# A change to a kernel

A Trainium2 kernel in Tile for eight cores. Each change is traced through the code before it is run; then its result is given, and at the end why.

## The inputs

From the reference program:

~~~python
kernel_name = 'mk_sandwich_d1_jaxref_r4_96e569'
~~~

The reference program's inputs, by name, type and shape, before any split over the cores:

~~~text
L0_attn_hidden_states: bfloat16 [16, 512, 512]
L0_attn_Wq: bfloat16 [512, 512]
L0_attn_bq: bfloat16 [512]
L0_attn_Wk: bfloat16 [512, 512]
L0_attn_bk: bfloat16 [512]
L0_attn_Wv: bfloat16 [512, 512]
L0_attn_bv: bfloat16 [512]
L0_attn_Wo: bfloat16 [512, 512]
L0_attn_bo: bfloat16 [512]
L0_ffn_gate_w: bfloat16 [1408, 512]
L0_ffn_up_w: bfloat16 [1408, 512]
L0_ffn_down_w: bfloat16 [512, 1408]
L0_ffn_gate_s: bfloat16 [1408]
L0_ffn_up_s: bfloat16 [1408]
L0_ffn_down_s: bfloat16 [512]
~~~

## The kernel

This version passes the check below.

~~~python
import numpy as np
import ml_dtypes
import concourse.bass as bass
from concourse import mybir
BF = mybir.dt.bfloat16
F32 = mybir.dt.float32
ACT = mybir.ActivationFunctionType
OP = mybir.AluOpType
P = 128
EPS = 1e-5
def input_shard_spec():
    eight = ("core_a", "core_b", "hbm")
    return {
        "L0_attn_hidden_states": (eight, None, None),
        "L0_attn_Wo": (eight, None),
        "L0_ffn_gate_w": ("core_a", ("core_b", "hbm")),
        "L0_ffn_up_w": ("core_a", ("core_b", "hbm")),
        "L0_ffn_gate_s": ("core_a",),
        "L0_ffn_up_s": ("core_a",),
        "L0_ffn_down_w": (eight, None),
        "L0_ffn_down_s": (eight,),
    }
def rope_tables():
    dim, T = 16, 512
    theta = 10000.0 ** (-np.arange(0, dim, 2, dtype=np.float64) / dim)
    t = np.arange(T)
    temporal = np.floor((t // 144) * 0.5)
    ang = (t + temporal)[None, :] * theta[:, None]
    d = np.arange(P) % 8
    return np.cos(ang)[d], np.sin(ang)[d]
INF = float("inf")
class Plan:
    def __init__(self):
        self.t = {"pe": 0.0, "act": 0.0, "dve": 0.0, "pool": 0.0}
        self.ready = {}
        self.freed = {}
        self.size = {}
        self.count = {}
    def run(self, eng, ns, *deps):
        self.t[eng] = max([self.t[eng], *deps]) + ns
        return self.t[eng] + 100
    def ring(self, name, size):
        self.size[name], self.count[name], self.freed[name] = size, 0, {}
    def avail(self, name, n=1):
        k = self.count[name] + n - 1 - self.size[name]
        return 0.0 if k < 0 else max(self.freed[name].get(j, INF) for j in range(max(0, k - n + 1), k + 1))
    def take(self, name):
        self.count[name] += 1
        return self.count[name] - 1
    def free(self, name, k, t):
        self.freed[name][k] = t
    def at(self, *keys):
        return max(self.ready.get(k, INF) for k in keys)
def trace_streams(plan, streams):
    live = []
    for g in streams:
        r = next(g, None)
        if r is not None:
            live.append([g, r])
    while live:
        best, best_t = None, INF
        now = plan.t["pe"]
        for s in live:
            when, ring = s[1]
            t = when()
            for r in ring:
                t = max(t, plan.avail(r))
            t = max(t, now)
            if t < best_t:
                best, best_t = s, t
            if t <= now + 60:
                break
        assert best is not None, "no stream can go on"
        r = next(best[0], None)
        if r is None:
            live.remove(best)
        else:
            best[1] = r
def kernel(tc, ins, outs):
    nc = tc.nc
    bf = ml_dtypes.bfloat16
    x_in = ins["L0_attn_hidden_states"]
    out = outs[0]
    cosv, sinv = rope_tables()
    rot = np.zeros((P, P))
    for h in range(8):
        for d in range(8):
            rot[h * 16 + d, h * 16 + d + 8] = -1.0
            rot[h * 16 + d + 8, h * 16 + d] = 1.0
    even = ((np.arange(P) // 16) % 2 == 0).astype(np.float64)
    consts = np.concatenate([np.eye(P), rot.T, np.stack([even, 1 - even], axis=1), cosv, sinv], axis=1).astype(bf)
    c_dram = nc.inline_tensor(consts, name="k_consts")
    plan = Plan()
    run, ready, at = plan.run, plan.ready, plan.at
    COL = 0.53
    with (
        tc.tile_pool(name="const", bufs=1) as cp,
        tc.tile_pool(name="work", bufs=2) as wp,
        tc.tile_pool(name="psc", bufs=2, space=bass.MemoryType.PSUM, reuse_waits="tile") as psc,
        tc.tile_pool(name="pav", bufs=1, space=bass.MemoryType.PSUM, reuse_waits="tile") as pav,
        tc.tile_pool(name="pfl", bufs=3, space=bass.MemoryType.PSUM, reuse_waits="tile") as pfl,
    ):
        cst = cp.tile([P, 1282], BF, name="cst")
        nc.scalar.dma_start(out=cst[:, 0:258], in_=c_dram[:, 0:258])
        ident, rmat, mskb = cst[:, 0:128], cst[:, 128:256], cst[:, 256:258]
        cos, sin = cst[:, 258:770], cst[:, 770:1282]
        x = cp.tile([P, 8, 512], BF, name="x")
        for h in range(2):
            nc.sync.dma_start(out=x[:, 2 * h:2 * h + 2, :], in_=x_in[0, h * 256:(h + 1) * 256, :].rearrange("(a p) c -> p a c", p=P))
        big = cp.tile([P, 8, 1024], BF, name="rawbig", tag="eo", bufs=2)
        wall = big[:].rearrange("p a b -> p (a b)")
        wraw = {}
        for k, (n, eng) in enumerate((("Wq", nc.scalar), ("Wk", nc.sync), ("Wv", nc.scalar))):
            wraw[n] = wall[:, k * 2048:(k + 1) * 2048].rearrange("p (a c) -> p a c", a=4)
            eng.dma_start(out=wraw[n], in_=ins["L0_attn_" + n].rearrange("(a p) c -> p a c", p=P))
        bqk = cp.tile([P, 2, 4], BF, name="bqk")
        for i, n in enumerate(("bq", "bk")):
            nc.gpsimd.dma_start(out=bqk[:, i, :], in_=ins["L0_attn_" + n].rearrange("(a p) -> p a", p=P))
        nc.sync.dma_start(out=cst[:, 258:1282], in_=c_dram[:, 258:1282])
        bvb = cp.tile([P, 512], BF, name="bvb")
        nc.sync.dma_start(out=bvb[:], in_=ins["L0_attn_bv"].rearrange("(a c) -> a c", a=1).broadcast_to([P, 512]))
        vaug = cp.tile([P, 8, 32, 32], BF, name="vaug")
        neghalf = cp.tile([P, 8], F32, name="neghalf")
        nc.vector.memset(neghalf[:], -0.5)
        nc.vector.memset(vaug[:, 0:4, :, 16:32], 1.0)
        big2 = cp.tile([P, 8, 1024], BF, name="rawbig2", tag="eo", bufs=2)
        wall2 = big2[:].rearrange("p a b -> p (a b)")
        WC = 2368
        mine = wall2[:, 0:WC]
        graw = wall2[:, 2368:2368 + 1536].rearrange("p (i a c) -> p i a c", i=2, a=6)
        draw = wall2[0:64, 3904:3904 + 1408]
        oraw = wall2[0:64, 5312:5312 + 512]
        gsc = cp.tile([P, 2, 6], BF, name="gsc")
        dsc = cp.tile([64, 1], BF, name="dsc")
        for i, n in enumerate(("gate", "up")):
            w = ins[f"L0_ffn_{n}_w"]
            s = ins[f"L0_ffn_{n}_s"]
            nc.sync.dma_start(out=graw[:, i, 0:5, :], in_=w[0:640, :].rearrange("(a p) c -> p a c", p=P))
            nc.gpsimd.dma_start(out=graw[0:64, i, 5, :], in_=w[640:704, :])
            nc.gpsimd.dma_start(out=gsc[:, i, 0:5], in_=s[0:640].rearrange("(a p) -> p a", p=P))
            nc.gpsimd.dma_start(out=gsc[0:64, i, 5:6], in_=s[640:704].rearrange("(p a) -> p a", a=1))
        nc.sync.dma_start(out=x[:, 4:8, :], in_=x_in[1].rearrange("(a p) c -> p a c", p=P))
        nc.sync.dma_start(out=oraw, in_=ins["L0_attn_Wo"][:, :])
        for lo, hi, at_ in ((0, 640, 0), (704, 1344, 640), (640, 704, 1280), (1344, 1408, 1344)):
            nc.sync.dma_start(out=draw[:, at_:at_ + hi - lo], in_=ins["L0_ffn_down_w"][:, lo:hi])
        nc.gpsimd.dma_start(out=dsc[:], in_=ins["L0_ffn_down_s"].rearrange("(p a) -> p a", a=1))
        bob = cp.tile([P, 512], BF, name="bob")
        nc.sync.dma_start(out=bob[:], in_=ins["L0_attn_bo"].rearrange("(a c) -> a c", a=1).broadcast_to([P, 512]))
        bqkf = cp.tile([P, 2, 4], F32, name="bqkf")
        msk = cp.tile([P, 2], F32, name="msk")
        wT = {n: cp.tile([P, 4, 512], BF, name="T" + n) for n in ("Wv", "Wq", "Wk")}
        hT = [cp.tile([P, 4, 512], BF, name=f"hT{b}") for b in range(2)]
        qr = [cp.tile([P, 4, 512], BF, name=f"qr{b}") for b in range(2)]
        kr = [[cp.tile([P, 4, 512], BF, name=f"kr{b}{e}") for e in range(2)] for b in range(2)]
        every = cp.tile([P, 8, WC], BF, name="every")
        ev = every[:].rearrange("p (a c) f -> p a c f", a=2)
        x1 = cp.tile([P, 8, 512], BF, name="x1")
        plan.ring("sc", 2)
        plan.ring("av", 1)
        plan.ring("fl", 3)
        plan.ring("pt", 6)
        for n, size in (("h1", 2), ("ln", 3), ("dn", 2), ("qk", 2), ("OT", 2), ("h2", 2), ("hd", 2), ("o", 2)):
            plan.ring(n, size)
        plan.t.update(pe=0, act=3000, dve=2500, pool=9000)
        for k, v in (("x", (3500, 4200)), ("xb", (15000, 15000))):
            ready[k] = v
        ready.update(Wq=5200, Wk=6200, Wv=7200, tab=10000, ffnw=17000)
        def fill(shape, dt):
            return pfl.tile(shape, dt, name="fl", tag="fl"), plan.take("fl")
        def copy(eng, dst, src):
            (nc.vector.tensor_copy if eng == "dve" else nc.scalar.copy)(dst, src)
        def when(*keys):
            return lambda: at(*keys)
        def norm(src, dst, src_t, then, kind, bufs):
            mv = wp.tile([P, 2], F32, name="mv", tag="mv" + kind, bufs=bufs)
            st = wp.tile([P, 6], F32, name="st", tag="st" + kind, bufs=bufs)
            r = wp.tile([P, 1], F32, name="rstd", tag="rstd" + kind, bufs=bufs)
            nc.vector.bn_stats(st[:], src)
            nc.vector.bn_aggr(mv[:], st[:])
            nc.gpsimd.tensor_scalar(r[:], mv[:, 1:2], EPS, None, OP.add)
            nc.gpsimd.tensor_tensor(r[:], r[:], neghalf[:, 0:1], OP.pow)
            t = run("pool", 500, run("dve", 720, src_t))
            yield (lambda: t), ()
            nc.vector.tensor_scalar(dst, src, mv[:, 0:1], r[:, 0:1], OP.subtract, OP.mult)
            then.append(run("dve", 300, t))
        def consts_in():
            yield (lambda: 5000), ()
            nc.vector.tensor_copy(msk[:], mskb)
            nc.vector.tensor_copy(bqkf[:], bqk[:])
            run("dve", 200)
            yield (lambda: 20000), ()
            nc.gpsimd.memset(vaug[:, 4:8, :, 16:32], 1.0)
            run("pool", 2500)
        def wprep(n):
            yield when(n), ("sc",)
            ps = psc.tile([P, 4, 512], BF, name="sc", tag="sc")
            k = plan.take("sc")
            for c2 in range(2):
                for cb in range(2):
                    for ob in range(4):
                        nc.tensor.transpose(ps[:, c2 * 2 + cb, ob * P:(ob + 1) * P], wraw[n][:, ob, (c2 * 2 + cb) * P:(c2 * 2 + cb + 1) * P], ident)
                t = run("pe", 1024 * COL * 1.5)
                eng = "act" if c2 == 0 else "dve"
                copy(eng, wT[n][:, c2 * 2:c2 * 2 + 2, :], ps[:, c2 * 2:c2 * 2 + 2, :])
                te = run(eng, 700, t)
                if c2 == 0:
                    yield (lambda: 0), ()
            ready["T" + n] = te
            plan.free("sc", k, te)
        def ln1(b, tb):
            src_t = (lambda: ready["x"][tb // 2]) if b == 0 else (lambda: ready["xb"][0])
            yield src_t, ("h1",)
            kh = plan.take("h1")
            h = wp.tile([P, 512], BF, name="h1", tag="h1")
            got = []
            yield from norm(x[:, b * 4 + tb, :], h[:], src_t(), got, "h1", 2)
            yield (lambda: got[0]), ("fl",)
            ps, k = fill([P, 4, P], BF)
            for cb in range(4):
                nc.tensor.transpose(ps[:, cb, :], h[:, cb * P:(cb + 1) * P], ident)
            t = run("pe", 512 * COL)
            plan.free("h1", kh, t)
            eng = "act" if tb % 2 else "dve"
            copy(eng, hT[b][:, :, tb * P:(tb + 1) * P], ps[:])
            te = run(eng, 450 if eng == "act" else 331, t)
            ready["hT", b, tb] = te
            plan.free("fl", k, te)
        def vproj(b, tb):
            yield when("TWv", ("hT", b, tb)), ("fl",)
            ps, k = fill([P, 512], F32)
            for cb in range(4):
                nc.tensor.matmul(ps[:], hT[b][:, cb, tb * P:(tb + 1) * P], wT["Wv"][:, cb, :], start=cb == 0, stop=cb == 3)
            t = run("pe", 2048 * COL)
            nc.vector.tensor_tensor(vaug[:, b * 4 + tb, :, 0:16], ps[:].rearrange("p (h d) -> p h d", d=16),
                                    bvb[:].rearrange("p (h d) -> p h d", d=16), OP.add)
            te = run("dve", 650, t)
            ready["v", b, tb] = te
            plan.free("fl", k, te)
        def qkproj(b, ob, i):
            n = ("Wq", "Wk")[i]
            yield when("T" + n, *[("hT", b, tb) for tb in range(4)]), ("fl", "qk")
            kq = plan.take("qk")
            ps, k = fill([P, 512], F32)
            for cb in range(4):
                nc.tensor.matmul(ps[:], wT[n][:, cb, ob * P:(ob + 1) * P], hT[b][:, cb, :], start=cb == 0, stop=cb == 3)
            t = run("pe", 2048 * COL)
            raw = wp.tile([P, 512], BF, name="qkraw", tag="qkraw")
            nc.scalar.activation(raw[:], ps[:], ACT.Identity, bias=bqkf[:, i, ob:ob + 1])
            te = run("act", 570, t)
            plan.free("fl", k, te)
            t1 = wp.tile([P, 512], BF, name="t1", tag="t1")
            nc.gpsimd.tensor_tensor(t1[:], raw[:], cos, OP.mult)
            t1t = run("pool", 1107, te)
            yield (lambda: te), ("fl",)
            rp, k = fill([P, 512], F32)
            nc.tensor.matmul(rp[:], rmat, raw[:], start=True, stop=True)
            t = run("pe", 512 * COL)
            t2 = wp.tile([P, 512], BF, name="t2", tag="t2")
            nc.vector.tensor_tensor(t2[:], rp[:], sin, OP.mult)
            plan.free("fl", k, run("dve", 600, t))
            yield (lambda: t1t), ()
            if i == 0:
                nc.vector.tensor_tensor(qr[b][:, ob, :], t1[:], t2[:], OP.add)
                ready["q", b, ob] = t = run("dve", 335, t1t)
            else:
                nc.vector.tensor_tensor(t1[:], t1[:], t2[:], OP.add)
                for e in range(2):
                    nc.vector.tensor_scalar(kr[b][e][:, ob, :], t1[:], msk[:, e:e + 1], None, OP.mult)
                ready["k", b, ob] = t = run("dve", 900, t1t)
            plan.free("qk", kq, t)
        def share_weights():
            yield when("ffnw"), ("fl",)
            ps, k = fill([P, 1024], BF)
            for g in range(4):
                nc.tensor.transpose(ps[:, g * 64:(g + 1) * 64], oraw[:, g * P:(g + 1) * P], ident[0:64, 0:64])
            t = run("pe", 256 * COL)
            nc.vector.tensor_copy(mine[:, 2112:2368], ps[:, 0:256])
            plan.free("fl", k, run("dve", 200, t))
            for i in range(2):
                for lo, hi, pn in ((0, 5, P), (5, 6, 64)):
                    g = graw[0:pn, i, lo:hi, :]
                    s = gsc[0:pn, i, lo:hi].unsqueeze(2).broadcast_to([pn, hi - lo, P])
                    if i == 0:
                        nc.vector.tensor_tensor(g, g, s, OP.mult)
                    else:
                        nc.vector.scalar_tensor_tensor(g, g, 0.5, s, OP.mult, OP.mult)
                    td = run("dve", 450 if lo == 0 else 150)
                yield (lambda: td), ("fl",)
                ps, k = fill([P, 1024], BF)
                for j in range(6):
                    pn = P if j < 5 else 64
                    nc.tensor.transpose(ps[:, j * P:j * P + pn], graw[0:pn, i, j, :], ident[0:pn, 0:pn])
                t = run("pe", 704 * COL)
                nc.vector.tensor_copy(mine[:, i * 704:(i + 1) * 704], ps[:, 0:704])
                plan.free("fl", k, run("dve", 450, t))
            nc.vector.tensor_scalar(draw, draw, dsc[:, 0:1], None, OP.mult)
            td = run("dve", 700)
            yield (lambda: td), ("fl",)
            ps, k = fill([P, 1024], BF)
            for j in range(11):
                nc.tensor.transpose(ps[:, j * 64:(j + 1) * 64], draw[:, j * P:(j + 1) * P], ident[0:64, 0:64])
            t = run("pe", 704 * COL)
            nc.vector.tensor_copy(mine[:, 1408:2112], ps[:, 0:704])
            t = run("dve", 450, t)
            plan.free("fl", k, t)
            with tc.collective(replica_groups=[list(range(8))], shared_outs=[every[:]], sems=1) as cc:
                inc = cc.remote_dma_broadcast_einops(every[:], mine, remote_sem=cc.sems[0], repeat="R p f -> S p R f")
                cc.wait_inc(cc.sems[0], inc, acquire=[every[:]])
            ready["every"] = run("pool", 1000, t) + 22000
        def gu_mm(ps, i, blk, h2):
            o = i * 704
            for cb in range(4):
                if blk < 10:
                    nc.tensor.matmul(ps, ev[:, blk // 5, cb, o + (blk % 5) * P:o + (blk % 5) * P + P], h2[:, cb, :],
                                     start=cb == 0, stop=cb == 3)
                else:
                    for a in range(2):
                        nc.tensor.matmul(ps[64 * a:64 * a + 64], ev[:, a, cb, o + 640:o + 704], h2[:, cb, :],
                                         start=cb == 0, stop=cb == 3, tile_position=(0, 64 * a), skip_group_check=True)
        OT, h2s, hds, os_ = {}, {}, {}, {}
        kOT, kh2, khd, ko = {}, {}, {}, {}
        def post_attn(b, c, qb):
            tb = b * 4 + c * 2 + qb
            yield when("every", *[("OT", b, c, g) for g in range(4)]), (("fl", "ln", "h2") if qb == 0 else ("fl", "ln"))
            ps, k = fill([P, 512], F32)
            kl = plan.take("ln")
            if qb == 0:
                kh2[b, c] = plan.take("h2")
                h2s[b, c] = wp.tile([P, 4, 256], BF, name="h2T", tag="h2T")
            for g in range(4):
                nc.tensor.matmul(ps[:], OT[b, c][:, g, qb * P:(qb + 1) * P], every[:, :, 2112 + g * 64:2112 + (g + 1) * 64],
                                 start=g == 0, stop=g == 3)
            t = run("pe", 2048 * COL)
            if qb == 1:
                plan.free("OT", kOT[b, c], t)
            y = wp.tile([P, 512], BF, name="y", tag="ln", bufs=3)
            nc.vector.tensor_tensor(y[:], ps[:], bob[:], OP.add)
            t = run("dve", 600, t)
            plan.free("fl", k, t)
            got = []
            yield from norm(y[:], y[:], t, got, "ln", 3)
            nc.vector.tensor_tensor(x1[:, tb, :], y[:], x[:, tb, :], OP.add)
            t = run("dve", 335)
            got = []
            yield from norm(x1[:, tb, :], y[:], t, got, "l2", 3)
            yield (lambda: got[0]), ("fl",)
            ps, k = fill([P, 4, P], BF)
            for cb in range(4):
                nc.tensor.transpose(ps[:, cb, :], y[:, cb * P:(cb + 1) * P], ident)
            t = run("pe", 512 * COL)
            plan.free("ln", kl, t)
            copy("act", h2s[b, c][:, :, qb * P:(qb + 1) * P], ps[:])
            te = run("act", 450, t)
            plan.free("fl", k, te)
            ready["h2", b, c, qb] = te
        def gateup(b, c):
            yield when(("h2", b, c, 0), ("h2", b, c, 1)), ("hd",)
            khd[b, c] = plan.take("hd")
            h2 = h2s[b, c]
            hd = hds[b, c] = wp.tile([P, 11, 256], BF, name="hd", tag="hd")
            for blk in range(11):
                yield (lambda: 0), ("fl",)
                ps, k = fill([P, 2, 256], F32)
                for i in range(2):
                    gu_mm(ps[:, i, :], i, blk, h2)
                t = run("pe", 2048 * COL)
                th = wp.tile([P, 256], BF, name="th", tag="th", bufs=3)
                nc.scalar.activation(th[:], ps[:, 0, :], ACT.Tanh, scale=0.5)
                a = wp.tile([P, 256], BF, name="a", tag="a")
                nc.vector.scalar_tensor_tensor(a[:], th[:], 1.0, ps[:, 0, :], OP.add, OP.mult)
                nc.vector.tensor_tensor(hd[:, blk, :], a[:], ps[:, 1, :], OP.mult)
                t = run("dve", 680, run("act", 270, t))
                plan.free("fl", k, t)
            ready["hd", b, c] = t
            plan.free("h2", kh2[b, c], t)
        def down(b, c, qb):
            yield when(("hd", b, c)), (("fl", "dn", "o") if qb == 0 else ("fl", "dn"))
            kd = plan.take("dn")
            if qb == 0:
                ko[b, c] = plan.take("o")
                os_[b, c] = wp.tile([P, 2, 512], BF, name="o", tag="o")
            tb = b * 4 + c * 2 + qb
            hd = hds[b, c]
            ps, k = fill([P, 512], F32)
            for lo, hi in ((0, 4), (4, 8), (8, 11)):
                for blk in range(lo, hi):
                    nc.tensor.matmul(ps[:], hd[:, blk, qb * P:(qb + 1) * P], every[:, :, 1408 + blk * 64:1408 + (blk + 1) * 64],
                                     start=blk == 0, stop=blk == 10)
                t = run("pe", 512 * (hi - lo) * COL)
                if hi < 11:
                    yield (lambda: 0), ()
            if qb == 1:
                plan.free("hd", khd[b, c], t)
            y = wp.tile([P, 512], BF, name="y2", tag="dn")
            nc.scalar.copy(y[:], ps[:])
            t = run("act", 478, t)
            plan.free("fl", k, t)
            o = os_[b, c]
            got = []
            yield from norm(y[:], y[:], t, got, "dn", 2)
            nc.vector.tensor_tensor(o[:, qb, :], y[:], x1[:, tb, :], OP.add)
            ready["o", b, c, qb] = t = run("dve", 335)
            plan.free("dn", kd, t)
        def send(b, c):
            yield when(("o", b, c, 0), ("o", b, c, 1)), ()
            o = os_[b, c]
            eo = cp.tile([P, 8, 1024], BF, name="eo", tag="eo", bufs=2)
            with tc.collective(replica_groups=[list(range(8))], shared_outs=[eo[:]], sems=1) as cc:
                inc = cc.remote_dma_broadcast_einops(eo[:], o[:].rearrange("p q h -> p (q h)"), remote_sem=cc.sems[0], repeat="R p f -> S p R f")
                cc.wait_inc(cc.sems[0], inc, acquire=[eo[:]])
            ov = out.rearrange("(r b) (c q p) h -> b c q p r h", b=2, c=2, q=2, p=P)
            for qb in range(2):
                nc.sync.dma_start(out=ov[b, c, qb], in_=eo[:, :, qb * 512:(qb + 1) * 512])
            plan.free("o", ko[b, c], plan.t["pe"] + 8000)
        steps = [(b, c, g, kb) for b in range(2) for c in range(2) for g in range(4) for kb in range(2 * (c + 1))]
        queue = []
        def scores():
            for b, c, g, kb in steps:
                q0 = c * 256
                qs = max(q0, kb * P)
                w = q0 + 256 - qs
                pts = []
                for half in range(2):
                    yield (lambda: max(at(("q", b, g), ("k", b, g)), plan.avail("pt"))), ("sc",)
                    sc = psc.tile([P, 2, 2, 256], F32, name="sc", tag="sc")
                    k = plan.take("sc")
                    for e in range(2):
                        for r in range(2):
                            rg = half * 2 + r
                            sl = slice(32 * rg, 32 * rg + 32)
                            nc.tensor.matmul(sc[:, r, e, 0:w], kr[b][e][sl, g, kb * P:(kb + 1) * P],
                                             qr[b][sl, g, qs:qs + w], start=e == 0, stop=True, skip_group_check=True)
                    t = run("pe", 260 * w / 256)
                    pt = wp.tile([P, 2, 2, 256], BF, name="pt", tag="pt", bufs=6)
                    kp = plan.take("pt")
                    nc.scalar.activation(pt[:, :, :, 0:w], sc[:, :, :, 0:w], ACT.Exp, scale=0.25)
                    t = run("act", 904 if w == 256 else 478, t)
                    plan.free("sc", k, t)
                    if kb * P >= q0:
                        nc.gpsimd.affine_select(pt[:, :, :, 0:P], pt[:, :, :, 0:P], [[0, 2], [0, 2], [1, P]], OP.is_ge, 0.0,
                                                base=0, channel_multiplier=-1)
                        t = run("pool", 558, t)
                    pts.append((pt, kp, t))
                queue.append(pts)
        def weigh():
            for n, (b, c, g, kb) in enumerate(steps):
                q0 = c * 256
                qs = max(q0, kb * P)
                w = q0 + 256 - qs
                nkb = 2 * (c + 1)
                yield (lambda: max(at(("v", b, kb)), max(p[2] for p in queue[n])) if len(queue) > n else INF), (("av", "OT") if g == 0 else ("av",)) if kb == 0 else ()
                pts = queue[n]
                if kb == 0:
                    av = pav.tile([P, 2, 256], F32, name="av", tag="av")
                    ka = plan.take("av")
                for e in range(2):
                    for cg in range(4):
                        nc.tensor.matmul(av[32 * cg:32 * cg + 32, e, qs - q0:256], vaug[:, b * 4 + kb, g * 8 + 2 * cg + e, :],
                                         pts[cg // 2][0][:, cg % 2, e, 0:w], start=(kb == 0 and e == 0), stop=kb == nkb - 1,
                                         tile_position=(0, 32 * cg), skip_group_check=True)
                t = run("pe", 350 * w / 256)
                for p in pts:
                    plan.free("pt", p[1], t)
                if kb < nkb - 1:
                    continue
                ut = wp.tile([P, 2, 8, 32], F32, name="ut", tag="ut")
                nc.vector.transpose(ut[:].rearrange("p e k d -> p (e k d)"), av[:].rearrange("p e q -> p (e q)"))
                plan.free("av", ka, run("dve", 600, t))
                rc = wp.tile([P, 16, 1], F32, name="rc", tag="rc")
                u3 = ut[:].rearrange("p e k d -> p (e k) d")
                nc.vector.reciprocal(rc[:], u3[:, :, 16:17])
                on = wp.tile([P, 8, 2, 16], BF, name="on", tag="on")
                nc.vector.tensor_tensor(on[:].rearrange("p k e d -> p e k d"), ut[:, :, :, 0:16],
                                        rc[:].rearrange("p (e k) a -> p e k a", e=2).broadcast_to([P, 2, 8, 16]), OP.mult)
                if g == 0:
                    kOT[b, c] = plan.take("OT")
                    OT[b, c] = wp.tile([P, 4, 256], BF, name="OT", tag="OT")
                nc.vector.transpose(OT[b, c][:, g, :], on[:].rearrange("p k e d -> p (k e d)"))
                ready["OT", b, c, g] = run("dve", 900)
        streams = [weigh(), scores(), consts_in()]
        streams += [wprep("Wq")] + [ln1(0, tb) for tb in range(4)] + [wprep("Wk")]
        streams += [qkproj(0, 0, 0), qkproj(0, 0, 1), wprep("Wv")]
        streams += [vproj(0, 0), vproj(0, 1), qkproj(0, 1, 0), qkproj(0, 1, 1), vproj(0, 2), vproj(0, 3)]
        streams += [share_weights()]
        for g in range(2, 4):
            streams += [qkproj(0, g, 0), qkproj(0, g, 1)]
        streams += [ln1(1, tb) for tb in range(4)] + [vproj(1, tb) for tb in range(4)]
        for g in range(4):
            streams += [qkproj(1, g, 0), qkproj(1, g, 1)]
        for b in range(2):
            for c in range(2):
                streams += [post_attn(b, c, 0), post_attn(b, c, 1), gateup(b, c), down(b, c, 0), down(b, c, 1), send(b, c)]
        E = mybir.EngineType
        with tc.manual_schedule(engines={E.PE, E.Activation, E.DVE}):
            trace_streams(plan, streams)
~~~

## The check

Each version is built for the chip and then run in the instruction-level simulator with its race detector on. The run must end, and the outputs must be finite and agree with the reference within bounds. A version can fail by a data race, a semaphore race, a deadlock, NaN or inf, wrong values, a read of memory that it has not written, or a refusal by the build. The simulator fills memory that was never written with NaN and refuses most reads of bytes that still belong to an earlier tile. Tile gives a tile its slot at its first write; tiles of one tag take their slots in the order in which the code first writes them, while other ready work may be reordered; a deadlock over slots is found when the kernel is built.

## Change 1, to the kernel above

~~~diff
--- before.py
+++ after.py
@@ -101,51 +101,55 @@
         tc.tile_pool(name="pfl", bufs=3, space=bass.MemoryType.PSUM, reuse_waits="tile") as pfl,
     ):
         cst = cp.tile([P, 1282], BF, name="cst")
-        nc.scalar.dma_start(out=cst[:, 0:258], in_=c_dram[:, 0:258])
         ident, rmat, mskb = cst[:, 0:128], cst[:, 128:256], cst[:, 256:258]
         cos, sin = cst[:, 258:770], cst[:, 770:1282]
         x = cp.tile([P, 8, 512], BF, name="x")
+        big = cp.tile([P, 8, 1024], BF, name="rawbig", tag="eo", bufs=2)
+        wall = big[:].rearrange("p a b -> p (a b)")
+        wraw = {n: wall[:, k * 2048:(k + 1) * 2048].rearrange("p (a c) -> p a c", a=4) for k, n in enumerate(("Wq", "Wk", "Wv"))}
+        def load_w(eng, n):
+            eng.dma_start(out=wraw[n], in_=ins["L0_attn_" + n].rearrange("(a p) c -> p a c", p=P))
+        def spread(name, n):
+            t = cp.tile([P, 512], BF, name=name)
+            nc.sync.dma_start(out=t[:], in_=ins["L0_attn_" + n].rearrange("(a c) -> a c", a=1).broadcast_to([P, 512]))
+            return t
         for h in range(2):
             nc.sync.dma_start(out=x[:, 2 * h:2 * h + 2, :], in_=x_in[0, h * 256:(h + 1) * 256, :].rearrange("(a p) c -> p a c", p=P))
-        big = cp.tile([P, 8, 1024], BF, name="rawbig", tag="eo", bufs=2)
-        wall = big[:].rearrange("p a b -> p (a b)")
-        wraw = {}
-        for k, (n, eng) in enumerate((("Wq", nc.scalar), ("Wk", nc.sync), ("Wv", nc.scalar))):
-            wraw[n] = wall[:, k * 2048:(k + 1) * 2048].rearrange("p (a c) -> p a c", a=4)
-            eng.dma_start(out=wraw[n], in_=ins["L0_attn_" + n].rearrange("(a p) c -> p a c", p=P))
+        nc.scalar.dma_start(out=cst[:, 0:258], in_=c_dram[:, 0:258])
+        load_w(nc.scalar, "Wq")
         bqk = cp.tile([P, 2, 4], BF, name="bqk")
         for i, n in enumerate(("bq", "bk")):
-            nc.gpsimd.dma_start(out=bqk[:, i, :], in_=ins["L0_attn_" + n].rearrange("(a p) -> p a", p=P))
+            nc.sync.dma_start(out=bqk[:, i, :], in_=ins["L0_attn_" + n].rearrange("(a p) -> p a", p=P))
+        load_w(nc.sync, "Wk")
         nc.sync.dma_start(out=cst[:, 258:1282], in_=c_dram[:, 258:1282])
-        bvb = cp.tile([P, 512], BF, name="bvb")
-        nc.sync.dma_start(out=bvb[:], in_=ins["L0_attn_bv"].rearrange("(a c) -> a c", a=1).broadcast_to([P, 512]))
+        load_w(nc.sync, "Wv")
+        bvb = spread("bvb", "bv")
         vaug = cp.tile([P, 8, 32, 32], BF, name="vaug")
         neghalf = cp.tile([P, 8], F32, name="neghalf")
         nc.vector.memset(neghalf[:], -0.5)
-        nc.vector.memset(vaug[:, 0:4, :, 16:32], 1.0)
+        nc.gpsimd.memset(vaug[:, 0:4, :, 16:32], 1.0)
         big2 = cp.tile([P, 8, 1024], BF, name="rawbig2", tag="eo", bufs=2)
         wall2 = big2[:].rearrange("p a b -> p (a b)")
         WC = 2368
         mine = wall2[:, 0:WC]
         graw = wall2[:, 2368:2368 + 1536].rearrange("p (i a c) -> p i a c", i=2, a=6)
-        draw = wall2[0:64, 3904:3904 + 1408]
+        dr0 = wall2[0:64, 3904:3904 + 1408]
         oraw = wall2[0:64, 5312:5312 + 512]
+        draw = wall2[0:64, 5824:5824 + 1408]
         gsc = cp.tile([P, 2, 6], BF, name="gsc")
         dsc = cp.tile([64, 1], BF, name="dsc")
         for i, n in enumerate(("gate", "up")):
             w = ins[f"L0_ffn_{n}_w"]
             s = ins[f"L0_ffn_{n}_s"]
             nc.sync.dma_start(out=graw[:, i, 0:5, :], in_=w[0:640, :].rearrange("(a p) c -> p a c", p=P))
-            nc.gpsimd.dma_start(out=graw[0:64, i, 5, :], in_=w[640:704, :])
-            nc.gpsimd.dma_start(out=gsc[:, i, 0:5], in_=s[0:640].rearrange("(a p) -> p a", p=P))
-            nc.gpsimd.dma_start(out=gsc[0:64, i, 5:6], in_=s[640:704].rearrange("(p a) -> p a", a=1))
+            nc.sync.dma_start(out=graw[0:64, i, 5, :], in_=w[640:704, :])
+            nc.sync.dma_start(out=gsc[:, i, 0:5], in_=s[0:640].rearrange("(a p) -> p a", p=P))
+            nc.sync.dma_start(out=gsc[0:64, i, 5:6], in_=s[640:704].rearrange("(p a) -> p a", a=1))
+        nc.sync.dma_start(out=dr0, in_=ins["L0_ffn_down_w"][:, :])
+        nc.sync.dma_start(out=dsc[:], in_=ins["L0_ffn_down_s"].rearrange("(p a) -> p a", a=1))
+        nc.sync.dma_start(out=oraw, in_=ins["L0_attn_Wo"][:, :])
         nc.sync.dma_start(out=x[:, 4:8, :], in_=x_in[1].rearrange("(a p) c -> p a c", p=P))
-        nc.sync.dma_start(out=oraw, in_=ins["L0_attn_Wo"][:, :])
-        for lo, hi, at_ in ((0, 640, 0), (704, 1344, 640), (640, 704, 1280), (1344, 1408, 1344)):
-            nc.sync.dma_start(out=draw[:, at_:at_ + hi - lo], in_=ins["L0_ffn_down_w"][:, lo:hi])
-        nc.gpsimd.dma_start(out=dsc[:], in_=ins["L0_ffn_down_s"].rearrange("(p a) -> p a", a=1))
-        bob = cp.tile([P, 512], BF, name="bob")
-        nc.sync.dma_start(out=bob[:], in_=ins["L0_attn_bo"].rearrange("(a c) -> a c", a=1).broadcast_to([P, 512]))
+        bob = spread("bob", "bo")
         bqkf = cp.tile([P, 2, 4], F32, name="bqkf")
         msk = cp.tile([P, 2], F32, name="msk")
         wT = {n: cp.tile([P, 4, 512], BF, name="T" + n) for n in ("Wv", "Wq", "Wk")}
@@ -161,10 +165,8 @@
         plan.ring("pt", 6)
         for n, size in (("h1", 2), ("ln", 3), ("dn", 2), ("qk", 2), ("OT", 2), ("h2", 2), ("hd", 2), ("o", 2)):
             plan.ring(n, size)
-        plan.t.update(pe=0, act=3000, dve=2500, pool=9000)
-        for k, v in (("x", (3500, 4200)), ("xb", (15000, 15000))):
-            ready[k] = v
-        ready.update(Wq=5200, Wk=6200, Wv=7200, tab=10000, ffnw=17000)
+        plan.t.update(pe=0, act=3700, dve=300, pool=3500)
+        ready.update(x=(3200, 4000), xb=(20000, 20000), Wq=5600, Wk=7200, Wv=10500, ffnw=18000)
         def fill(shape, dt):
             return pfl.tile(shape, dt, name="fl", tag="fl"), plan.take("fl")
         def copy(eng, dst, src):
@@ -184,10 +186,10 @@
             nc.vector.tensor_scalar(dst, src, mv[:, 0:1], r[:, 0:1], OP.subtract, OP.mult)
             then.append(run("dve", 300, t))
         def consts_in():
-            yield (lambda: 5000), ()
+            yield (lambda: 7500), ()
             nc.vector.tensor_copy(msk[:], mskb)
             nc.vector.tensor_copy(bqkf[:], bqk[:])
-            run("dve", 200)
+            ready["bias"] = run("dve", 200)
             yield (lambda: 20000), ()
             nc.gpsimd.memset(vaug[:, 4:8, :, 16:32], 1.0)
             run("pool", 2500)
@@ -238,7 +240,7 @@
             plan.free("fl", k, te)
         def qkproj(b, ob, i):
             n = ("Wq", "Wk")[i]
-            yield when("T" + n, *[("hT", b, tb) for tb in range(4)]), ("fl", "qk")
+            yield when("bias", "T" + n, *[("hT", b, tb) for tb in range(4)]), ("fl", "qk")
             kq = plan.take("qk")
             ps, k = fill([P, 512], F32)
             for cb in range(4):
@@ -293,7 +295,9 @@
                 t = run("pe", 704 * COL)
                 nc.vector.tensor_copy(mine[:, i * 704:(i + 1) * 704], ps[:, 0:704])
                 plan.free("fl", k, run("dve", 450, t))
-            nc.vector.tensor_scalar(draw, draw, dsc[:, 0:1], None, OP.mult)
+            d4 = dr0.rearrange("p (a x) -> p a x", a=2)
+            for lo, hi, at_ in ((0, 640, 0), (640, 704, 1280)):
+                nc.vector.tensor_scalar(draw[:, at_:at_ + 2 * (hi - lo)].rearrange("p (a x) -> p a x", a=2), d4[:, :, lo:hi], dsc[:, 0:1], None, OP.mult)
             td = run("dve", 700)
             yield (lambda: td), ("fl",)
             ps, k = fill([P, 1024], BF)
@@ -305,8 +309,10 @@
             plan.free("fl", k, t)
             with tc.collective(replica_groups=[list(range(8))], shared_outs=[every[:]], sems=1) as cc:
                 inc = cc.remote_dma_broadcast_einops(every[:], mine, remote_sem=cc.sems[0], repeat="R p f -> S p R f")
+                t = run("pool", 1000, t) + 14000
+                yield (lambda: t), ()
                 cc.wait_inc(cc.sems[0], inc, acquire=[every[:]])
-            ready["every"] = run("pool", 1000, t) + 22000
+            ready["every"] = t
         def gu_mm(ps, i, blk, h2):
             o = i * 704
             for cb in range(4):
@@ -407,6 +413,8 @@
             eo = cp.tile([P, 8, 1024], BF, name="eo", tag="eo", bufs=2)
             with tc.collective(replica_groups=[list(range(8))], shared_outs=[eo[:]], sems=1) as cc:
                 inc = cc.remote_dma_broadcast_einops(eo[:], o[:].rearrange("p q h -> p (q h)"), remote_sem=cc.sems[0], repeat="R p f -> S p R f")
+                t = run("pool", 1000) + 9000
+                yield (lambda: t), ()
                 cc.wait_inc(cc.sems[0], inc, acquire=[eo[:]])
             ov = out.rearrange("(r b) (c q p) h -> b c q p r h", b=2, c=2, q=2, p=P)
             for qb in range(2):
@@ -491,5 +499,5 @@
             for c in range(2):
                 streams += [post_attn(b, c, 0), post_attn(b, c, 1), gateup(b, c), down(b, c, 0), down(b, c, 1), send(b, c)]
         E = mybir.EngineType
-        with tc.manual_schedule(engines={E.PE, E.Activation, E.DVE}):
+        with tc.manual_schedule(engines={E.PE, E.Activation, E.DVE, E.Pool}):
             trace_streams(plan, streams)
~~~

### Trace

1. The diff, hunk by hunk.
 - Load hunk: reorders the loads, adds `load_w` and `spread`, moves the small loads from `nc.gpsimd` to `nc.sync`, moves one `vaug` memset from Vector to GpSimd, loads `down_w` whole into `dr0` (columns 3904:5312), and shifts `draw` to 5824:7232.
 - Plan hunk: new start times; drops `tab`; changes `xb`, `Wv` and `ffnw`.
 - `consts_in`: starts at 7500 and sets `ready["bias"]`.
 - `qkproj`: waits on `"bias"`.
 - `share_weights`: two `tensor_scalar` from `dr0` into `draw`, and a `yield` between the broadcast and `cc.wait_inc`.
 - `send`: the same `yield` inside its collective.
 - Last line: `E.Pool` joins the manually ordered engines.

2. Column ranges of `big2`, which has 8192 per partition: `mine` 0:2368, `graw` 2368:3904, `dr0` 3904:5312, `oraw` 5312:5824, `draw` 5824:7232. None overlaps and the end is below 8192. The tile sizes are unchanged, so SBUF does not grow.

3. Does the split copy give the old layout of `draw`? Before, columns 0:640 went to 0, 704:1344 to 640, 640:704 to 1280 and 1344:1408 to 1344.
 - `d4` is [64, 2, 704]. First trip (0, 640, 0): `draw[:, 0:1280]` seen as [64, 2, 640] takes a=0 from columns 0:640 and a=1 from 704:1344.
 - Second trip (640, 704, 1280): `draw[:, 1280:1408]` seen as [64, 2, 64] takes 640:704 and 1344:1408.
 - The four places match. All 1408 columns are written before the eleven transposes of `draw[:, j * P:(j + 1) * P]`, the last being 1280:1408. Input and output are distinct, so no in-place hazard arises. Both operands are bf16 SBUF on partitions 0:64, with `dsc` a [64, 1] scalar, which VectorE may read at its own dtype.

4. Are the moved DMAs legal on the SP queue? The Trainium skill's DMA page reserves casts and accumulates for GpSimd; these loads do neither, since reference and tiles are both handled as bf16 by the passing loads. The strided `bqk` and `gsc` loads become one descriptor per element: 128 × 5 = 640 elements for `gsc`, far below 65,535 per engine. `dr0` loads 64 full rows.

5. `wraw` keeps its three views: Wq 0:2048, Wk 2048:4096, Wv 4096:6144 of `big`. Each is loaded before any stream is traced. In `spread` the tile is held in a variable `t` for both biases; would `bvb` and `bob` share one slot under a tag `t`? Both calls pass an explicit `name`, `bvb` and `bob`. The comprehension tiles `hT{b}` and `qr{b}` have no variable name and one buffer, yet live together by their names, so the explicit name is what separates tiles here.

6. New plan keys. `tab` is read nowhere in the printed code. `"bias"` is set in `consts_in` after the copies to `msk` and `bqkf`, and `at` returns INF for it until then. `consts_in` has a finite time of 7500, so it always gets its turn, and every `qkproj` is traced after the copies. That is a stricter order than the original.

7. `vaug`: batch 0's ones now come from `nc.gpsimd.memset`, traced before any `weigh`. Batch 1's memset is traced at 20000. Could a batch 1 `weigh` be traced earlier? It needs `("v", 1, kb)`, hence `ln1(1, tb)` whose time is `xb` = 20000. `consts_in` stands earlier in the list, and the pick uses `t < best_t` strictly, so at an equal time it goes first. Tile then orders the write before the matmul reads. The uninitialised-read question closes on the list order.

8. With Pool in trace order, can Pool block something it needs? One order now runs through PE, ACT, DVE and Pool, so an instruction can wait only on earlier traced ones if slots also follow that order.
 - `t1` has two slots; `plan.ring("qk", 2)` is freed only after the DVE reads are traced, so a third Pool write to `t1` follows its release.
 - `rstd` of kind `h1` has two slots under ring `h1` of 2; kinds `ln` and `l2` have three under ring `ln` of 3; kind `dn` has two under ring `dn` of 2.
 - `pt` has six slots under ring `pt` of 6, and `affine_select` is traced directly after its Exp.
 No cycle appears.

9. Pool halts at `cc.wait_inc`. Each core puts its broadcast earlier in its Pool order than that wait, and all cores trace the same plan. In `share_weights`, Pool work placed between the two depends on compute that does not read `every`, because `ready["every"]` is set only after the wait. So peers can always reach their own sends.

10. Late binding: `yield (lambda: t), ()` in both generators reads `t`, which stays unchanged until the resume. In `send`, `t` is assigned just above. Its finite time keeps the assertion "no stream can go on" from firing.

11. Slots of `eo`: two, first written in the order `big`, `big2`, eo(0,0), eo(0,1), eo(1,0), eo(1,1). Now a send stays open over a yield. Can eo(1,0) be requested before eo(0,0)'s output DMAs are traced? `down(1, 0, 0)` needs ring `o` of size 2, whose first entry is freed only at the end of `send(0, 0)`, after those DMAs. So eo(1,0) always finds its reader traced. eo(0,1) takes `big2`'s slot, whose last reader is the broadcast of `mine`, traced long before.

12. Can two collectives be open at once? The `share_weights` one closes before `every` is ready, and sends need `every`. A second send needs most of `gateup(0, 1)`, 11 × 1085 ns, about 12 us, plus `down`, against a planned hold of about 10 us. Overlap is unlikely in the plan. What `tc.collective` does with other streams' instructions traced inside it is not printed, and the Trainium skill does not say; no printed line forbids it.

13. Semaphores: each collective still takes `sems=1` and waits with `wait_inc` for the `inc` of its own broadcast. The read of `every` and of `eo` still follows `acquire`, in trace order. No wait has been removed.

14. Weighing: no shown line yields wrong data, an unwritten read or a cycle. The riskiest new access is the open collective across a yield with Pool in fixed order; it is closed for slots by `plan.ring` for `o` and for data by `ready["every"]` being set after `wait_inc`. The residue is the builder's treatment of interleaved instructions inside the collective, where a deadlock or a refusal would be the likeliest failure. The forecast is a pass.

Verdict before the run: it passes the check (chance of passing: 73 in 100).

### Result

The version passed the check.

## Why change 1 passed

A near version read memory that it had not written, or went out of bounds:

~~~text
concourse.bass_interp.WorkerFailure: Worker process crashed during simulation: 1 (exit code 1), 2 (exit code 1), 3 (exit code 1), 4 (exit code 1), 5 (exit code 1), 6 (exit code 1), 7 (exit code 1), 8 (exit code 1)
Worker 1 raised RuntimeError: Attempt to read data for sbuf tensor bqkf_145 (id: 17) accessed memory that's uninitialized
(The other workers' errors are in this exception's `raised`, and on stderr.)
~~~

From that version to this one:

~~~diff
--- before.py
+++ after.py
@@ -118,8 +118,8 @@
         nc.scalar.dma_start(out=cst[:, 0:258], in_=c_dram[:, 0:258])
         load_w(nc.scalar, "Wq")
-        load_w(nc.sync, "Wk")
         bqk = cp.tile([P, 2, 4], BF, name="bqk")
         for i, n in enumerate(("bq", "bk")):
             nc.sync.dma_start(out=bqk[:, i, :], in_=ins["L0_attn_" + n].rearrange("(a p) -> p a", p=P))
+        load_w(nc.sync, "Wk")
         nc.sync.dma_start(out=cst[:, 258:1282], in_=c_dram[:, 258:1282])
         load_w(nc.sync, "Wv")
@@ -187,8 +187,8 @@
             then.append(run("dve", 300, t))
         def consts_in():
-            yield (lambda: 9500), ()
+            yield (lambda: 7500), ()
             nc.vector.tensor_copy(msk[:], mskb)
             nc.vector.tensor_copy(bqkf[:], bqk[:])
-            run("dve", 200)
+            ready["bias"] = run("dve", 200)
             yield (lambda: 20000), ()
             nc.gpsimd.memset(vaug[:, 4:8, :, 16:32], 1.0)
@@ -241,5 +241,5 @@
         def qkproj(b, ob, i):
             n = ("Wq", "Wk")[i]
-            yield when("T" + n, *[("hT", b, tb) for tb in range(4)]), ("fl", "qk")
+            yield when("bias", "T" + n, *[("hT", b, tb) for tb in range(4)]), ("fl", "qk")
             kq = plan.take("qk")
             ps, k = fill([P, 512], F32)
~~~

The easiest place to break is the bias of the Q and K projections. `bqkf` is written once, in `consts_in`, by `nc.vector.tensor_copy(bqkf[:], bqk[:])`, and read in `qkproj` as `bias=bqkf[:, i, ob:ob + 1]`. `trace_streams` decides which is traced first, from planned times. A read traced before its only write has no write to wait for.

The near version held `consts_in` back to 9500 and let `qkproj` wait only for `"T" + n` and the `hT` keys. A `qkproj` could then be picked first, and the run stopped with sbuf tensor `bqkf_145` read while "uninitialized". The message does not name the reader, but the `ACT.Identity` activation is the only instruction in the code that reads `bqkf`.

Here `ready["bias"] = run("dve", 200)` follows the copy, and the time that `when("bias", ...)` gives is INF until it is set, so the order no longer hangs on estimates. The start at 7500 only makes it early. The kernel before the change had no such key and relied on its start of 5000 preceding the transposed weights.

The collectives held open over a yield are safe too: `cc.wait_inc` executes nothing and holds no engine (settled tool fact). Later accesses to `every` and `eo` wait through `acquire`, and `ready["every"]` is set afterwards.

The trace in hindsight. The forecast was right. Step 6 decided it: the `"bias"` key forces the copies into the trace before every `qkproj`. Step 9 is false in "Pool halts at `cc.wait_inc`": the call only declares a count, by default executes nothing and holds no engine, and the buffers in `acquire=` carry the wait; its finding that peers reach their sends stands. Step 4 leaned on the passing loads for the input dtype of `bqk`, `gsc` and `dsc`, whose loads stood on GpSimd, where casts are allowed; the list of inputs gives them as bfloat16, like the tiles, and the pass agrees that the builder takes them on the SP queue. The pass also settles step 12's doubt about other streams traced inside an open collective. Neither is a finding about the chip.

To carry over. When a planner's time estimates decide the order in which streams are traced, check that each consumer of a constant written once inside a stream is gated by a key set after the write, or is held behind it by the list order as in step 7, since a start time alone does not order the two.
